# A change to a kernel

A Trainium2 kernel in raw Bass. Each change is traced through the code before it is run; then its result is given, and at the end why.

## The inputs

The reference program's inputs, by name, type and shape:

~~~text
L0_attn_a_x: float32 [4, 1024, 128]
L0_attn_a_W_kv_down: float32 [128, 128]
L0_attn_a_W_k_up: float32 [128, 128]
L0_attn_a_W_v_up: float32 [128, 128]
L0_attn_a_W_q: float32 [128, 128]
L0_attn_a_W_q_rope: float32 [128, 32]
L0_attn_a_W_k_rope: float32 [128, 32]
L0_attn_a_W_o: float32 [128, 128]
L0_attn_b_Wq: float32 [128, 128]
L0_attn_b_Wk: float32 [128, 128]
L0_attn_b_Wv: float32 [128, 128]
L0_ffn_router_w: float32 [8, 128]
L0_ffn_w1: float32 [8, 128, 512]
L0_ffn_b1: float32 [8, 512]
L0_ffn_w2: float32 [8, 512, 128]
L0_ffn_b2: float32 [8, 128]
~~~

## The kernel

This version passes the check below. Parts that the changes do not touch are left out, as marked.

~~~python
from contextlib import ExitStack
import concourse.bass as bass
from concourse import mybir
F32 = mybir.dt.float32
BF16 = mybir.dt.bfloat16
F32R = mybir.dt.float32r
I32, U32 = mybir.dt.int32, mybir.dt.uint32
ALU = mybir.AluOpType
ACT = mybir.ActivationFunctionType
AX = mybir.AxisListType
P = 128
B, T, D = 4, 1024, 128
NC = T // P
HALF = 512
NHALF = T // HALF
CPH = HALF // P
HD = 8
GH = 4
NG = D // HD // GH
STEPS = B * NG
DR = 32
NE, HID = 8, 512
# ... lines 23 to 31 left out
PRIME = 2
# ... lines 33 to 36 left out
def mk_program(nc, x_in, w_kv_down, w_k_up, w_v_up, w_q, w_q_rope, w_k_rope, w_o, wq_b, wk_b, wv_b,
               router_w, w1, b1, w2, b2, cos2, sin2, out):
    ctx = ExitStack()
    with ctx:
# ... lines 41 to 46 left out
        def sem(name, primed=True):
            names[0] += 1
            if primed and spare_sems:
                made = spare_sems.pop()
            else:
                made = ctx.enter_context(nc.semaphore(f"{name}_{names[0]}"))
            (fresh if primed else bare).append(made)
            return made
# ... lines 55 to 68 left out
        ident = sb("ident", [P, P])
# ... lines 70 to 72 left out
        wa = sb("wa", [P, 5, D])
# ... lines 74 to 84 left out
        y_all = v_all
# ... lines 86 to 105 left out
        bank = [pb(f"bank{i}") for i in range(4)]
# ... lines 107 to 112 left out
        def load():
# ... lines 114 to 116 left out
            with nc.Block() as block:
                @block.sync
                def _(e):
# ... lines 120 to 141 left out
                def _(e):
# ... lines 143 to 172 left out
                def _(e):
# ... lines 174 to 180 left out
                def _(e):
# ... lines 182 to 216 left out
        class Norm:
            def __init__(self, buf):
                self.xn_buf = [buf(f"xn{i}", [P, NC, D]) for i in range(2)]
                self.xnT_buf = [buf(f"xnT{i}", [P, T]) for i in range(2)]
                self.stats, self.lnv = buf("stats", [P, B * NC, 6]), buf("lnv", [P, 5, B * NC])
                self.var, self.std = sem("ln_var"), sem("ln_std")
                self.xn, self.tr, self.ev = sem("ln_xn"), sem("ln_tr"), sem("ln_ev")
                self.ch = sem("ln_chain")
# ... lines 225 to 247 left out
            def vector(self, e, b, par):
                e.wait_ge(self.tr, PRIME + (b - 1) * NHALF)
                for c in range(NC):
                    at = bass.ds(b * NC + c, 1)
                    ins = e.tensor_scalar(self.xn_buf[par][:, c, :], x_sb[:, at, :].rearrange("p o d -> p (o d)"),
                                          self.lnv[:, 2, at], self.lnv[:, 0, at], ALU.subtract, ALU.mult)
                    if c % CPH == CPH - 1:
                        ins.then_inc(self.xn, 1)
            def tensor(self, e, b, par):
                for h in range(NHALF):
                    e.wait_ge(self.ev, PRIME + (b - 1) * NHALF + h + 1)
                    e.wait_ge(self.xn, PRIME + b * NHALF + h + 1)
                    for c in range(CPH):
                        ins = e.transpose(bank[h][:, c * P:(c + 1) * P], self.xn_buf[par][:, h * CPH + c, :], ident[:, :])
                    ins.then_inc(self.tr, 1)
# ... lines 263 to 268 left out
        def project(latent, ahead_of):
            buf, give_back = of_phase()
            ln = Norm(buf)
            two = range(2)
# ... lines 273 to 286 left out
            with nc.Block() as block:
                @block.tensor
                def _(e):
# ... lines 290 to 328 left out
                def _(e):
# ... lines 330 to 366 left out
                def _(e):
                    ln.vector_stats(e)
                    ln.vector(e, 0, 0)
                    def body(b, par, ahead):
# ... lines 371 to 383 left out
                        if latent:
                            for h in range(NHALF):
# ... lines 386 to 391 left out
                                e.tensor_tensor(rot[h][:, 0, :], rot[h][:, 1, :], rot[h][:, 2, :], ALU.add).then_inc(s_rr, 1)
# ... lines 393 to 397 left out
                def _(e):
# ... lines 399 to 408 left out
                def _(e):
# ... lines 410 to 433 left out
        class CausalStacks:
            NBUF = 3
            def __init__(self, buf):
                self.q, self.k = [], []
                self.s_one = sem("causal_ones", False)
                self.s_in = [[sem(f"causal_stack{i}{J}", False) for J in range(NHALF)] for i in range(self.NBUF)]
                self.grow(buf)
# ... lines 441 to 467 left out
        def attend_causal(stacks, results):
            scale = float((HD + DR) ** -0.5)
            LEAD, NBUF = 27, stacks.NBUF
            FIRST, SECOND = 8, 16
            NP = FIRST + SECOND
            LAST = STEPS * NP
# ... lines 474 to 480 left out
            s_oev, s_ot, s_y, s_ych = sem("o_ev"), sem("o_turned"), sem("y"), sem("y_chain")
# ... lines 482 to 486 left out
            vst = [buf(f"vst{i}", [P, NC, GH, 32]) for i in range(2)]
            pT = buf("pT", [P, NPB, HALF])
            mx = [buf(f"mx{i}", [P, GH * CPH]) for i in range(2)]
            mx2 = [buf(f"mx2{i}", [P, 2, GH * CPH]) for i in range(2)]
# ... lines 491 to 504 stand in the diff
                s, n = divmod(t, NP)
                return 2 * s + (n >= FIRST)
            def unit(u):
                H = half_of(u // 2)
                kc, j = divmod(u - 2 * begins(H), GH)
                return H // 2, H % 2, kc, j, max(0, (kc - H % 2 * CPH) * P)
            def score_at(w):
                G = half_of(w)
                n = w - begins(G)
                if G % 2 == 0:
                    j, c = divmod(n, 2)
                    return G, j, [(2 * c, 0, (2 * c + 1) * P, True), (2 * c + 1, 0, (2 * c + 2) * P, True)]
                j, c = divmod(n, CPH)
                return G, j, [(c, 0, HALF, False), (c, 1, (c + 1) * P, True)]
            def spare_of(w):
                G, j, sides = score_at(w)
                return next((side * HALF + HALF - P for side, (_, _, width, _) in enumerate(sides) if width < HALF), None)
# ... lines 522 to 534 left out
            with nc.Block() as block:
                @block.tensor
                def _(e):
# ... lines 538 to 542 left out
                    def score(w, side):
                        G, j, sides = score_at(w)
                        c, kh, width, diag = sides[side]
                        at, col = G // 2 % NBUF, side * HALF
# ... lines 547 to 552 left out
                    def turn_max(w):
                        G, col = turns[w]
                        return e.transpose(wide[w % 2][0:2 * GH * CPH, col:col + P], mx2[G % 2][:, :, :].rearrange("p i m -> p (i m)"),
                                           ident[:, :])
                    def weigh(quad, half):
                        for i in range(GH):
# ... lines 559 to 561 left out
                            qs = slice(mid, HALF) if half else slice(q0, mid)
                            ins = e.matmul(bank[2 + J][32 * j:32 * (j + 1), qs], vst[s % 2][:, kc, j, :], pT[:, u % NPB, qs],
                                           start=(kc == 0 and half == 0), stop=(kc == (J + 1) * CPH - 1 and half == 1),
# ... lines 565 to 574 stand in the diff
                                e.wait_ge(s_row[H % 2], (H // 2 + 1) * 16)
                            if u >= 2:
                                e.wait_ge(s_p, PRIME + u - 1)
                            t_score(u)
                        if scores:
                            if w == begins(half_of(w)):
                                e.wait_ge(stacks.s_in[w // NP % NBUF][half_of(w) % 2], stacks.loaded(w // NP))
# ... lines 582 to 596 left out
                        if w == LAST + 2:
                            e.wait_ge(s_m2, PRIME + 2 * STEPS)
                            e.wait_ge(s_sf, LAST - 1)
                            turn_max(LAST).then_inc(s_s, 1)
                        if 0 <= t - 3 < LAST and t % 2:
# ... lines 602 to 604 left out
                            if (t - 3) % NP == 0:
                                e.wait_ge(s_vs, PRIME + (t - 3) // NP + 1)
                            if t - 3 == begins(half_of(t - 3)) and half_of(t - 3) >= 2:
                                e.wait_ge(s_y, PRIME + half_of(t - 3) - 1)
                                if half_of(t - 3) % 2 == 0 and half_of(t - 3) // 2 - 1 in LENT:
# ... lines 610 to 614 left out
                        if t - 3 in ends:
                            H = ends[t - 3]
                            e.wait_ge(s_oev, PRIME + H + 1)
# ... lines 618 to 626 stand in the diff
                        G, col = turns[w]
# ... lines 628 to 634 stand in the diff
                            G, j, ((c, _, left, _), (d, _, right, _)) = score_at(w)
                            e.wait_ge(s_s, w + 1)
# ... lines 637 to 650 left out
                        if t - 4 in ends:
                            H = ends[t - 4]
                            e.wait_ge(s_ot, PRIME + H + 1)
                            if H >= 1:
                                e.wait_ge(s_y, PRIME + H)
                            o = bank[2 + H % 2][:, :].rearrange("p (c j r) -> p c j r", c=CPH, j=GH)
                            e.reciprocal(rsum[:, :, :, :], o[:, :, :, HD:HD + 1]).then_inc(s_ych, 1)
                            e.wait_ge(s_ych, PRIME + H + 1)
                            dst = y_all[:, H // 2 // NG, H // 2 % NG, H % 2 * CPH:(H % 2 + 1) * CPH, :]
                            e.tensor_tensor(dst.rearrange("p c (j d) -> p c j d", j=GH), o[:, :, :, 0:HD],
                                            rsum[:, :, :, :].broadcast_to([P, CPH, GH, HD]), ALU.mult).then_inc(s_y, 1)
                        if t - 2 in step_at:
                            next(steps)
                            if t - 2 in last_of:
                                e.sem_inc(s_lent, 1)
                        if t in step_at:
# ... lines 667 to 673 stand in the diff
                                q0 = unit(u)[4]
                                e.wait_ge(s_st, PRIME + u + 1)
                                if u >= NPB:
                                    e.wait_ge(s_pv, PRIME + (u // GH - 1) * GH)
                                e.activation(pT[:, u % NPB, q0:HALF], bank[u % 2][:, q0:HALF], ACT.Exp, scale=scale).then_inc(s_p, 1)
                        if t - 1 in ends:
# ... lines 680 to 683 left out
                            e.activation(o_sb[:, :], bank[2 + H % 2][:, :], ACT.Copy).then_inc(s_oev, 1)
                        if t - 2 in step_at:
                            next(steps)
                @block.gpsimd
                def _(e):
# ... lines 689 to 695 left out
                        e.memset(v[:, :, :, HD:HD + 1], 1.0).then_inc(s_vz, 1)
                        e.wait_ge(s_vz, PRIME + n + 3)
# ... lines 698 to 709 stand in the diff
                            e.wait_ge(s_p, PRIME + (quad + 1) * GH)
                            tiles = pT[:, quad * GH % NPB:quad * GH % NPB + GH, q0:q0 + P]
# ... lines 712 to 726 left out
                        if t - 4 in ends:
                            H = ends[t - 4]
                            if H % 2 and H // 2 + 2 < STEPS:
                                s = H // 2 + 2
                                e.wait_ge(s_pv, PRIME + 2 * begins(H + 1))
                                e.tensor_copy(vst[s % 2][:, :, :, 0:HD],
                                              v_all[:, s // NG, s % NG, :, :].rearrange("p c (j d) -> p c j d", j=GH)).then_inc(s_vs, 1)
                @block.sync
                def _(e):
# ... lines 736 to 739 left out
                    for s in range(STEPS - NBUF):
                        e.wait_ge(s_st, PRIME + 2 * NP * (s + 1))
                        stacks.load(e, s + NBUF)
                    for i in range(2):
                        e.wait_ge(s_row[i], STEPS * 16)
                    for b in range(2):
                        e.wait_ge(routed.xn, PRIME + 2 * (b + 1))
# ... lines 747 to 751 left out
        class PlainStacks:
            NBUF = 3
            def __init__(self, buf):
                self.q = [buf(f"q_st{i}", [P, 2, T], BF16) for i in range(self.NBUF)]
                self.k = [buf(f"k_st{i}", [P, 2, T], BF16) for i in range(self.NBUF)]
                self.s_one = sem("plain_ones", False)
                self.s_in = [sem(f"plain_stack{i}", False) for i in range(self.NBUF)]
# ... lines 759 to 765 left out
            def head_rows(self, dst, t, s, r):
                rows = qk_dram[t].rearrange("n b (g d j) t -> n (b g) d j t", g=NG, j=GH)
                which, n = [pair[t] for pair in PAIRS], 0
                while n < len(which):
# ... lines 770 to 776 left out
                    part = rows[which[n]:which[n] + (1 if step == 0 else count), s, :, 2 * r:2 * r + 2, :]
                    if step == 0:
                        part = part.broadcast_to([count, HD, 2, T])
# ... lines 780 to 789 left out
        def attend_plain(stacks, results):
            scale = float(HD ** -0.5)
            LEAD, NP, NBUF = 26, 16, stacks.NBUF
# ... lines 793 to 800 left out
            s_oev, s_ot, s_y, s_ych = sem("o_ev"), sem("o_turned"), sem("y"), sem("y_chain")
# ... lines 802 to 812 left out
            join = JoinPlain(0)
            routed = Router(buf, 0, wide[1][:, HALF:2 * HALF], wide[0][:, HALF:2 * HALF], results)
# ... lines 815 to 837 left out
            with nc.Block() as block:
                @block.tensor
                def _(e):
# ... lines 841 to 862 left out
                    steps = in_turn(join.tensor(e), routed.tensor(e))
# ... lines 864 to 914 left out
                def _(e):
                    steps = by_step(in_turn(join.vector(e), routed.vector(e)))
                    for t in range(-LEAD, LAST + 8):
# ... lines 918 to 930 left out
                        if H is not None:
                            e.wait_ge(s_ot, PRIME + H + 1)
                            if H >= 1:
                                e.wait_ge(s_y, PRIME + H)
# ... lines 935 to 938 left out
                            e.tensor_tensor(dst.rearrange("p c (j d) -> p c j d", j=GH), o[:, :, :, 0:HD],
                                            rsum[:, :, :, :].broadcast_to([P, CPH, GH, HD]), ALU.mult).then_inc(s_y, 1)
                        if t == BEGIN:
                            e.wait_ge(s_y, PRIME + 4 * NG)
                        if t >= BEGIN:
                            next(steps, None)
                    drain(steps)
                @block.scalar
                def _(e):
                    steps = in_turn(join.scalar(e), routed.scalar(e))
                    for t in range(-LEAD, LAST + 8):
                        if 0 <= t < LAST:
                            for u in (2 * t, 2 * t + 1):
# ... lines 952 to 954 left out
                                e.activation(pT[:, u % NPB, :], bank[u % 2][:, :], ACT.Exp, scale=scale).then_inc(s_p, 1)
                        H = ends_half(t, 1)
                        if H is not None:
                            e.wait_ge(s_pv, PRIME + (H + 1) * NP * 2)
                            if H >= 1:
                                e.wait_ge(s_ot, PRIME + H)
                            e.activation(o_sb[:, :], bank[2 + H % 2][:, :], ACT.Copy).then_inc(s_oev, 1)
                        G = turns_max(t)
                        if G is not None:
# ... lines 964 to 966 left out
                            e.activation(nmp[G % 2][:, :], bank[2 + G % 2][0:GH * 3 * CPH, 0:P], ACT.Copy).then_inc(s_m, 1)
                        if t >= BEGIN:
                            next(steps, None)
                    drain(steps)
                @block.gpsimd
                def _(e):
# ... lines 973 to 981 left out
                    for t in range(-LEAD, LAST + 8):
                        H = ends_half(t, 3)
                        if H is not None and H % 2 and H // 2 + 2 < STEPS:
                            s = H // 2 + 2
                            e.wait_ge(s_pv, PRIME + (H + 1) * NP * 2)
                            e.tensor_copy(vst[s % 2][:, :, :, 0:HD],
                                          v_all[:, s // NG, s % NG, :, :].rearrange("p c (j d) -> p c j d", j=GH)).then_inc(s_vs, 1)
                        G = turns_max(t)
                        if G is not None:
# ... lines 991 to 993 left out
                            whole, part = mxw[G % 2], mx3[G % 2]
                            e.tensor_copy(part[:, :, 0, :], whole[:, :, :]).then_inc(s_mch, 1)
                            e.wait_ge(s_mch, PRIME + 3 * G + 1)
                            e.tensor_tensor(mxr[:, :, :], whole[:, :, :], part[:, :, 0, :], ALU.subtract).then_inc(s_mch, 1)
                            e.wait_ge(s_mch, PRIME + 3 * G + 2)
                            e.tensor_copy(part[:, :, 1, :], mxr[:, :, :]).then_inc(s_mch, 1)
                            e.wait_ge(s_mch, PRIME + 3 * G + 3)
                            e.tensor_tensor(part[:, :, 2, :], mxr[:, :, :], part[:, :, 1, :], ALU.subtract).then_inc(s_m3, 1)
                @block.sync
                def _(e):
# ... lines 1004 to 1006 left out
                    for t in range(-LEAD, LAST + 8):
                        G = turns_max(t)
                        if G is not None:
                            e.wait_ge(s_m, PRIME + G + 1)
                            s, J = divmod(G, 2)
# ... lines 1012 to 1016 left out
                        if H is not None and H % 2 and H // 2 + NBUF < STEPS:
                            e.wait_ge(s_st, PRIME + (H + 1) * NP * 2)
                            stacks.load(e, H // 2 + NBUF)
                    for i in range(2):
                        e.wait_ge(s_row[i], PRIME + STEPS * 64)
                    for b in range(2):
                        e.wait_ge(routed.xn, PRIME + 2 * (b + 1))
                        e.dma_start(xn_dram[0][b * T:(b + 1) * T, :].rearrange("(c p) d -> p c d", p=P), routed.xn_buf[b][:, :, :]
                                    ).then_inc(s_rows, 16)
                    e.wait_ge(s_rows, PRIME + 32)
# ... lines 1027 to 1081 stand in the diff
                self.h, self.add = h, sem("added")
            def gpsimd(self, e):
                return iter(())
            def tensor(self, e):
                for b in range(2):
                    yield
            def scalar(self, e):
                for b in range(2):
                    yield
            def vector(self, e):
                for b in range(2):
                    for g in range(NG):
                        at = 2 * self.h + b
                        rows = x_sb[:, at * NC:(at + 1) * NC, g * 32:(g + 1) * 32]
                        e.tensor_tensor(rows, rows, y_all[:, at, g, :, :], ALU.add).then_inc(self.add, 1)
                    if b:
                        self.added(e)
                    yield
                    yield
            def added(self, e):
                e.wait_ge(self.add, PRIME + 2 * NG)
# ... lines 1103 to 1106 left out
        def drain(steps):
            for _ in steps:
                pass
        def in_turn(*parts):
            for part in parts:
                yield from part
        class Router:
            STEPS = 30
            def __init__(self, buf, h, side, counts, kept):
                self.h, self.side = h, side
                self.stats, self.lnv = buf(f"stats{h}", [P, 2 * NC, 6]), buf(f"lnv{h}", [P, 5, 2 * NC])
                self.xn_buf = [buf(f"xn{h}{i}", [P, NC, D]) for i in range(2)]
                self.xnT = [buf(f"xnT{h}{i}", [P, HALF]) for i in range(2)]
                self.m = buf(f"row_max{h}", [P, 2 * NC])
                self.prob = buf(f"prob{h}", [P, NC, 2, NE])
                self.byrow = buf(f"byrow{h}", [P, P])
                self.count, self.count2 = buf(f"count{h}", [P, 3], BF16), buf(f"count2{h}", [P, 2], BF16)
                self.found, self.taken = kept["found"] if kept else buf(f"found{h}", [P, 1], I32), buf(f"taken{h}", [P, 1], I32)
                self.trials, self.passes = buf(f"trials{h}", [P, 3], I32), buf(f"passes{h}", [P, 3])
                self.digit, self.tail = buf(f"digit{h}", [P, 1]), buf(f"tail{h}", [P, 8])
                self.mask, self.tie, self.scan = (buf(f"{n}{h}", [P, P]) for n in ("mask", "tie", "scan"))
                self.last_one = kept["last_one"] if kept else buf(f"last_one{h}", [P, P])
                self.gate = kept["gate"] if kept else buf(f"gate{h}", [P, P])
                self.last_tok = kept["last_tok"] if kept else buf(f"last_tok{h}", [R, 1], U32)
                self.both, self.slot, self.gres = buf(f"both{h}", [P, P]), buf(f"slot{h}", [P, P]), buf(f"gres{h}", [P, NC, R])
                self.ch, self.var, self.std = sem("chain"), sem("ln_var"), sem("ln_std")
                self.xn, self.tr, self.ev, self.lg = sem("ln_xn"), sem("ln_tr"), sem("ln_ev"), sem("logits")
                self.sub, self.exp, self.pr, self.t = sem("max_off"), sem("exp"), sem("prob"), sem("prob_turned")
                self.cnt, self.tot, self.g, self.gt = sem("counted"), sem("totalled"), sem("slots_gates"), sem("slots_gates_turned")
                self.last_sum, self.last_at = sem("last_sum"), sem("last_at")
                self.known = sem("gates_known")
                self.logits = counts[:, 0:CPH * NE].rearrange("p (c e) -> p c e", c=CPH)
                self.totals = counts[:, CPH * NE:CPH * NE + 16]
            def xn_of(self, q, c):
                return self.xn_buf[q // 2][:, (q % 2) * CPH + c, :]
            def vector(self, e):
# ... lines 1143 to 1168 left out
                e.tensor_tensor(lnv[:, 3, :], lnv[:, 1, :], lnv[:, 3, :], ALU.add).then_inc(self.var, 1)
# ... lines 1170 to 1227 left out
                e.tensor_tensor_scan(scan, tie, tie, 0.0, ALU.add, ALU.max).then_inc(self.cnt, 1)
# ... lines 1229 to 1242 left out
                e.scalar_tensor_tensor(self.slot[:, :], scan, tail[:, 4:5], mask, ALU.add, ALU.mult).then_inc(self.g, 1)
# ... lines 1244 to 1256 left out
                e.tensor_reduce(tail[:, 5:6], self.both[:, :], AX.X, ALU.add).then_inc(self.last_sum, 1)
# ... lines 1258 to 1262 left out
            def scalar(self, e):
                yield
                e.wait_ge(self.var, PRIME + 1)
                e.activation(self.lnv[:, 4, :], self.lnv[:, 3, :], ACT.Sqrt).then_inc(self.std, 1)
                yield
                for q in range(4):
                    e.wait_ge(self.tr, PRIME + q + 1)
                    e.activation(self.xnT[q % 2][:, :], self.side[:, :], ACT.Copy).then_inc(self.ev, 1)
                    yield
                    yield
                rows = self.prob.rearrange("p c b e -> p (c b e)")
                e.wait_ge(self.sub, PRIME + 1)
                e.activation(rows, rows, ACT.Exp).then_inc(self.exp, 1)
                for i in range(10, self.STEPS):
                    yield
            def tensor(self, e):
                yield
                yield
                for q in range(4):
                    e.wait_ge(self.xn, PRIME + q + 1)
                    for c in range(CPH):
                        ins = e.transpose(self.side[:, c * P:(c + 1) * P], self.xn_of(q, c), ident[:, :])
                    ins.then_inc(self.tr, 1)
                    yield
                    e.wait_ge(self.ev, PRIME + q + 1)
                    for c in range(CPH):
                        ins = e.matmul(self.logits[:, c, :], self.xnT[q % 2][:, c * P:(c + 1) * P], rwt[:, :], start=True, stop=True)
                    ins.then_inc(self.lg, 1)
                    yield
                yield
                e.wait_ge(self.pr, PRIME + 1)
                e.transpose(self.side[:, 0:P], self.prob.rearrange("p c b e -> p (c b e)"), ident[:, :]).then_inc(self.t, 1)
                yield
                for i in range(NDIGIT):
                    e.wait_ge(self.cnt, PRIME + i + 1)
                    e.matmul(self.totals[:, 0:3], same_row[:, :], self.count[:, :], start=True, stop=True).then_inc(self.tot, 1)
                    yield
                e.wait_ge(self.cnt, PRIME + NDIGIT + 1)
                e.matmul(self.totals[:, 4:6], same_row[:, :], self.count2[:, :], start=True, stop=True)
                e.matmul(self.totals[:, 6:8], row_earlier[:, :], self.count2[:, :], start=True, stop=True).then_inc(self.tot, 1)
                yield
                e.wait_ge(self.g, PRIME + 2)
                e.transpose(self.side[:, 0:P], self.slot[:, :], ident[:, :])
                e.transpose(self.side[:, P:2 * P], self.gate[:, :], ident[:, :]).then_inc(self.gt, 1)
                yield
                e.wait_ge(self.last_sum, PRIME + 1)
                e.matmul(self.totals[:, 8:9], same_rowf[:, :], self.tail[:, 5:6], start=True, stop=True).then_inc(self.tot, 1)
                yield
        def ffn(last, first_half):
            buf, give_back = of_phase()
# ... lines 1313 to 1319 stand in the diff
            gsl = [buf(f"gsl{i}", [P, NMH, 1]) for i in range(4)]
            xg = [buf(f"xg{i}", [P, NMH, D]) for i in two]
            yg = [buf(f"yg{i}", [P, NMH, D]) for i in two]
            xgT = [buf(f"xgT{i}", [P, HALF]) for i in two]
            hT = buf("hT", [P, KH, HALF])
            xl, xlT = [buf(f"xl{h}", [R, D]) for h in two], [buf(f"xlT{h}", [P, 2, NE]) for h in two]
            hl, ylT = buf("hl", [P, KH, 2]), [buf(f"ylT{h}", [P, NC, 2, NE]) for h in two]
            yl_blk = [buf(f"yl_blk{h}", [P, 4, D]) for h in two]
            s_base, s_w, s_rows = [sem(f"base_out{h}") for h in two], [sem(f"weights{ex}") for ex in range(NE)], sem("rows_out")
            s_pick, s_pk, s_f, s_fch, s_ix, s_gk = (sem(n) for n in ("picks", "picks_read", "slot_facts", "facts_chain", "indices", "gates"))
            s_g = [sem(f"gathered{i}", False) for i in two]
            s_gl = [sem(f"last_gathered{h}", False) for h in two]
            s_sc = [sem(f"added{b}", False) for b in two]
            s_tr, s_xev, s_h, s_a = sem("turned"), sem("turned_ev"), sem("hidden"), sem("gelu")
            s_y, s_yev, s_yl = sem("expert_out"), sem("gated"), sem("last_out")
            s_lt, s_ltev, s_ylT, s_ylr, s_blk = (sem(n) for n in ("last_turned", "last_ev", "last_kept", "last_by_row", "last_blocks"))
            s_fin, s_add = sem("bias"), sem("bias_added")
            s_back, s_out = [sem(f"back{h}") for h in two], sem("out")
# ... lines 1338 to 1340 left out
            y_ps = bank[2]
# ... lines 1342 to 1352 left out
            with nc.Block() as block:
                @block.sync
                def _(e):
# ... lines 1356 to 1383 left out
                def _(e):
# ... lines 1385 to 1399 left out
                    def scatter(n):
# ... lines 1401 to 1403 left out
                        for b in two:
                            if n >= 1:
                                e.wait_ge(s_sc[b], 32 * n)
                            for m in (2 * b, 2 * b + 1):
                                e.indirect_dma_start(acc_dram[n // NE], bass.IndirectOffsetOnAxis(ap=idx[n % 4][:, m:m + 1], axis=0),
                                                     yg[n % 2][:, m, :], None, compute_op=ALU.add).then_inc(s_sc[b], 16)
                    drain(join.gpsimd(e))
                    e.wait_ge(s_primed, 1 + last)
# ... lines 1412 to 1422 left out
                def _(e):
# ... lines 1424 to 1435 left out
                    def turn_last(h):
                        e.wait_ge(s_gl[h], 16)
                        e.wait_ge(s_xev, PRIME + h * NE)
                        e.transpose(bank[0][:, 0:R], xl[h][:, :], ident[0:R, 0:R]).then_inc(s_lt, 1)
                        e.wait_ge(s_ltev, PRIME + h + 1)
                    def turn_out(h):
                        e.wait_ge(s_ylT, PRIME + h + 1)
                        e.transpose(yl_ps, ylT[h].rearrange("p c b e -> p (c b e)"), ident[:, :]).then_inc(s_ylr, 1)
# ... lines 1444 to 1453 left out
                                 start=False, stop=True, tile_position=(2 * R * r, 0), skip_group_check=True).then_inc(s_fin, 1)
                    e.wait_ge(s_primed, 1 + last)
# ... lines 1456 to 1462 stand in the diff
                        h, ex = divmod(n, NE)
                        if ex == 0:
# ... lines 1465 to 1467 left out
                        for m in range(NMH):
                            ins = e.transpose(bank[0][:, m * P:(m + 1) * P], xg[n % 2][:, m, :], ident[:, :])
# ... lines 1470 to 1478 left out
                        for k in range(KH):
                            tile_free(n * TILES + k)
# ... lines 1481 to 1488 stand in the diff
                            read_slots(NE)
                        if n == NE:
# ... lines 1491 to 1498 left out
                        for m in range(NMH):
                            for k in range(KH):
# ... lines 1501 to 1508 stand in the diff
                        if n == NE:
                            e.wait_ge(s_blk, PRIME + 1)
# ... lines 1511 to 1522 left out
                @block.scalar
                def _(e):
# ... lines 1525 to 1531 stand in the diff
                        if ex == 0:
                            e.wait_ge(s_lt, PRIME + h + 1)
                            e.activation(xlT[h].rearrange("p b e -> p (b e)"), bank[0][:, 0:R], ACT.Copy).then_inc(s_ltev, 1)
# ... lines 1535 to 1537 left out
                        e.activation(xgT[n % 2][:, :], bank[0][:, :], ACT.Copy).then_inc(s_xev, 1)
                        advance(other, n, 0)
                        for k in range(KH):
                            if k == 0:
                                e.wait_ge(s_y, PRIME + n)
# ... lines 1543 to 1545 left out
                        if n == 0:
                            drain(added)
# ... lines 1548 to 1557 left out
                def _(e):
# ... lines 1559 to 1568 left out
                    def index(n):
# ... lines 1570 to 1573 left out
                        e.tensor_tensor(idxf[:, :], fsb[:, :, 0], fsb[:, :, 1], ALU.add).then_inc(s_fch, 1)
                        e.tensor_tensor(gpart[:, :], fsb[:, :, 2], fsb[:, :, 3], ALU.add).then_inc(s_fch, 1)
                        if n >= 4:
                            for b in two:
# ... lines 1578 to 1580 left out
                        e.tensor_tensor(gsl[n % 4][:, :, 0], gpart[:, :], fsb[:, :, 4], ALU.add).then_inc(s_gk, 1)
                    def blocks(h):
                        e.wait_ge(s_yl, PRIME + NE * (h + 1))
                        e.tensor_copy(ylT[h][:, :, :, :], ylT_ps.rearrange("p e (o b) -> p o b e", o=1).broadcast_to([P, NC, 2, NE])
# ... lines 1585 to 1590 left out
                    def add_bias(h, q):
                        e.wait_ge(s_back[h], PRIME + 32)
                        e.wait_ge(s_fin, PRIME + 4 * h + q + 1)
                        rows = x_sb[:, h * 2 * NC:(h + 1) * 2 * NC, :].rearrange("p (b r c) d -> p r c b d", b=2, c=2)[:, q]
                        e.tensor_tensor(rows, fin_bank[h][q].rearrange("p (c b d) -> p c b d", c=2, b=2), rows, ALU.add).then_inc(s_add, 1)
                    other, added = by_step(half[1].vector(e)), by_step(join.vector(e))
                    pick(0)
# ... lines 1598 to 1604 stand in the diff
                    for n in range(UNITS):
                        h, ex = divmod(n, NE)
                        advance(other, n, 0)
# ... lines 1608 to 1611 left out
                        elif n == NE:
                            index(NE + 1)
                            pick(NE + 2)
                            index(NE + 2)
# ... lines 1616 to 1624 stand in the diff
                        if n == 0:
                            drain(added)
                        advance(other, n, 2)
                        advance(other, n, 3)
                        if n == 6:
                            drain(other)
                        e.wait_ge(s_y, PRIME + n + 1)
                        if n >= 2:
                            for b in two:
                                e.wait_ge(s_sc[b], 32 * (n - 1))
                        e.wait_ge(s_gk, PRIME + n + 1)
                        e.tensor_tensor(yg[n % 2][:, :, :], y_ps[:, :].rearrange("p (m d) -> p m d", m=NMH),
                                        gsl[n % 4][:, :, :].broadcast_to([P, NMH, D]), ALU.mult).then_inc(s_yev, 1)
# ... lines 1638 to 1644 left out
        misc, side = wide[1][:, 0:HALF], wide[1][:, HALF:2 * HALF]
        load()
        buf, give_back = of_phase()
        causal_stacks = CausalStacks(buf)
        project(True, causal_stacks)
        routed = attend_causal(causal_stacks, kept)
        give_back()
        ffn(False, routed)
        buf, give_back = of_phase()
        plain_stacks = PlainStacks(buf)
        project(False, plain_stacks)
        routed = attend_plain(plain_stacks, kept)
# ... lines 1657 to 1667 left out
def kernel(**inputs):
# ... lines 1669 to 1675 left out
    for name, a in named:
        arrays[f"in_{name}"] = a
        args.append(nc.dram_tensor(f"in_{name}", a.shape, mybir.dt.from_np(a.dtype), kind="ExternalInput").ap())
    args.append(nc.dram_tensor("out_0", (B, T, D), F32, kind="ExternalOutput").ap())
# ... lines 1680 to 1682 left out
~~~

## The check

Each version is built for the chip and then run in the instruction-level simulator with its race detector on. The run must end, and the outputs must be finite and agree with the reference within bounds. A version can fail by a data race, a semaphore race, a deadlock, NaN or inf, wrong values, a read of memory that it has not written, or a refusal by the build. The simulator fills memory that was never written with NaN and refuses most reads of bytes that still belong to an earlier tile.

## Change 1, to the kernel above

~~~diff
--- before.py
+++ after.py
@@ -491,14 +491,21 @@
             nmp = [buf(f"nmp{i}", [2 * GH * CPH, P], F32R) for i in range(2)]
             o_sb = buf("o_sb", [P, HALF])
             rsum = buf("rsum", [P, CPH, GH, 1])
-            join = JoinProjected(buf, 0, bank[2][:, :], bank[2][:, :], True)
-            routed = Router(buf, 0, bank[2][:, :], bank[2][:, HALF - 2 * CPH * NE:HALF], results)
+            stage = [buf(f"stage{i}", [P, NC, D]) for i in range(2)]
+            stT = [buf(f"stT{i}", [P, HALF]) for i in range(2)]
+            lent = bank[2][:, :]
+            joins = []
+            for b in range(3):
+                joins.append(JoinProjected(b, stage[b % 2], stT, lent, lent, joins[-1] if joins else None))
+            routed = Router(buf, 0, lent, lent[:, HALF - 2 * CPH * NE:HALF], results)
             s_rows, s_lent = sem("rows_out"), sem("bank_lent", False)
-            LENT = {8: (13, 15, 17, 19, 21, 23), 9: (13, 15, 17, 19), 10: (13, 15, 17, 19, 21, 23), 11: (13, 15, 17, 21, 23),
-                    12: (13, 15, 17, 19, 21, 23), 13: (13, 15, 17, 19, 21, 23), 14: (13, 15, 17, 19, 21)}
+            LENT = {8: (13, 15, 17, 19, 21, 23), 9: (13, 15, 17, 19, 21, 23), 10: (13, 15, 17, 19, 21, 23), 11: (13, 15, 19, 21, 23),
+                    12: (13, 15, 17, 19, 21, 23), 13: (13, 15, 17, 19, 21, 23), 14: (13, 15, 19), 15: (13, 15, 17, 19)}
             step_at = [NP * s + at for s, ats in LENT.items() for at in ats]
             last_of = {NP * s + ats[-1] for s, ats in LENT.items()}
-            assert len(step_at) == join.STEPS + routed.STEPS
+            steps_of = lambda part: in_turn(part(joins[0]), part(joins[1]), part(routed), part(joins[2]))
+            staged_at = {8 * NP + 5: 0, 8 * NP + 9: 1, 13 * NP + 5: 2}
+            assert len(step_at) == 3 * JoinProjected.STEPS + routed.STEPS
             def begins(H):
                 return H // 2 * NP + H % 2 * FIRST
             def half_of(t):
@@ -565,10 +572,13 @@
                                            tile_position=(0, 32 * j), skip_group_check=True)
                             if half:
                                 ins.then_inc(s_pv, 1)
-                    steps = in_turn(join.tensor(e), routed.tensor(e))
+                    steps = steps_of(lambda part: part.tensor(e))
                     for t in range(-LEAD, LAST + 10):
                         w, u = t + LEAD, 2 * t
                         tiles, scores = 0 <= t < LAST, w < LAST
+                        if t - 2 in step_at:
+                            e.wait_ge(s_y, PRIME + 2 * ((t - 2) // NP) + 1)
+                            next(steps)
                         if tiles:
                             H = half_of(t)
                             if t == begins(H):
@@ -618,9 +628,6 @@
                             for c in range(CPH):
                                 ins = e.transpose(bank[2 + H % 2][:, c * P:(c + 1) * P], o_sb[:, c * P:(c + 1) * P], ident[:, :])
                             ins.then_inc(s_ot, 1)
-                        if t - 1 in step_at:
-                            e.wait_ge(s_y, PRIME + 2 * ((t - 1) // NP) + 1)
-                            next(steps)
                 @block.vector
                 def _(e):
                     def keep_max(w):
@@ -628,7 +635,7 @@
                         if G >= 2:
                             e.wait_ge(s_row[G % 2], G // 2 * 16)
                         e.tensor_copy(nmp[G % 2][:, :], wide[w % 2][0:2 * GH * CPH, col:col + P]).then_inc(s_m, 1)
-                    steps = in_turn(join.vector(e), routed.vector(e))
+                    steps = steps_of(lambda part: part.vector(e))
                     for t in range(-LEAD, LAST + 10):
                         w = t + LEAD
                         if w < LAST:
@@ -667,7 +674,7 @@
                             next(steps)
                 @block.scalar
                 def _(e):
-                    steps = in_turn(join.scalar(e), routed.scalar(e))
+                    steps = steps_of(lambda part: part.scalar(e))
                     for t in range(-LEAD, LAST + 10):
                         if 0 <= t < LAST:
                             for u in (2 * t, 2 * t + 1):
@@ -698,12 +705,15 @@
                     for s in range(2):
                         e.tensor_copy(vst[s][:, :, :, 0:HD], v_all[:, s // NG, s % NG, :, :].rearrange("p c (j d) -> p c j d", j=GH)
                                       ).then_inc(s_vs, 1)
-                    staging = join.gpsimd(e)
+                    staging = iter(())
                     for t in range(-LEAD, LAST + 10):
-                        if t == 8 * NP + 5:
-                            e.wait_ge(s_y, PRIME + 4 * NG)
-                        if t >= 8 * NP + 5:
-                            next(staging, None)
+                        if t in staged_at:
+                            b = staged_at[t]
+                            e.wait_ge(s_y, PRIME + 2 * NG * (b + 1))
+                            if b >= 2:
+                                e.wait_ge(joins[0].t, PRIME + joins[b - 2].n + 2)
+                            staging = joins[b].gpsimd(e)
+                        next(staging, None)
                         if t % 2 == 0 and 2 <= t <= LAST and at_diagonal(t // 2 - 1):
                             quad = t // 2 - 1
                             q0 = unit(quad * GH)[4]
@@ -1027,55 +1037,52 @@
             give_back()
             return routed
         class JoinProjected:
-            STEPS = 8
-            def __init__(self, buf, h, turned, out, shared):
-                self.h, self.turned, self.out, self.shared = h, turned, out, shared
-                self.stage = buf(f"stage{h}", [P, 2, NC, D])
-                self.stT = [buf(f"stT{h}{i}", [P, HALF]) for i in range(2)]
-                self.g = sem(f"staged{h}", False)
-                self.t, self.ev, self.mm, self.add = sem("turned"), sem("turned_ev"), sem("o_proj"), sem("added")
+            STEPS = 4
+            def __init__(self, b, stage, stT, turned, out, after=None):
+                self.b, self.stage, self.stT, self.turned, self.out = b, stage, stT, turned, out
+                self.n = after.n + 2 if after else 0
+                self.g = after.g if after else sem("staged", False)
+                self.t, self.ev = (after.t, after.ev) if after else (sem("turned"), sem("turned_ev"))
+                self.mm, self.add = (after.mm, after.add) if after else (sem("o_proj"), sem("added"))
             def gpsimd(self, e):
-                for b in range(2):
-                    for g in range(NG):
-                        e.tensor_copy(self.stage[:, b, :, g * 32:(g + 1) * 32], y_all[:, 2 * self.h + b, g, :, :]).then_inc(self.g, 1)
-                        yield
+                for g in range(NG):
+                    e.tensor_copy(self.stage[:, :, g * 32:(g + 1) * 32], y_all[:, self.b, g, :, :]).then_inc(self.g, 1)
+                    yield
             def tensor(self, e):
-                for q in range(4):
-                    b, hh = divmod(q, 2)
-                    e.wait_ge(self.g, NG * (b + 1))
-                    if q >= 1 and self.shared:
-                        e.wait_ge(self.add, PRIME + q)
+                for q in range(2):
+                    if q == 0:
+                        e.wait_ge(self.g, NG * (self.n // 2 + 1))
+                    else:
+                        e.wait_ge(self.add, PRIME + self.n + q)
                     for c in range(CPH):
-                        ins = e.transpose(self.turned[:, c * P:(c + 1) * P], self.stage[:, b, hh * CPH + c, :], ident[:, :])
+                        ins = e.transpose(self.turned[:, c * P:(c + 1) * P], self.stage[:, q * CPH + c, :], ident[:, :])
                     ins.then_inc(self.t, 1)
                     yield
-                    e.wait_ge(self.ev, PRIME + q + 1)
-                    if q >= 1:
-                        e.wait_ge(self.add, PRIME + q)
+                    e.wait_ge(self.ev, PRIME + self.n + q + 1)
                     for c in range(CPH):
-                        ins = e.matmul(self.out[:, c * P:(c + 1) * P], self.stT[q % 2][:, c * P:(c + 1) * P], wa[:, 4, :],
+                        ins = e.matmul(self.out[:, c * P:(c + 1) * P], self.stT[q][:, c * P:(c + 1) * P], wa[:, 4, :],
                                        start=True, stop=True)
                     ins.then_inc(self.mm, 1)
                     yield
             def scalar(self, e):
-                for q in range(4):
-                    e.wait_ge(self.t, PRIME + q + 1)
-                    e.activation(self.stT[q % 2][:, :], self.turned[:, :], ACT.Copy).then_inc(self.ev, 1)
+                for q in range(2):
+                    e.wait_ge(self.t, PRIME + self.n + q + 1)
+                    e.activation(self.stT[q][:, :], self.turned[:, :], ACT.Copy).then_inc(self.ev, 1)
                     yield
                     yield
             def vector(self, e):
-                for q in range(4):
-                    yield
-                    yield
-                    yield
-                    e.wait_ge(self.mm, PRIME + q + 1)
-                    at = self.h * 2 * NC + q * CPH
+                for q in range(2):
+                    yield
+                    yield
+                    yield
+                    e.wait_ge(self.mm, PRIME + self.n + q + 1)
+                    at = self.b * NC + q * CPH
                     rows = x_sb[:, at:at + CPH, :]
                     e.tensor_tensor(rows, self.out[:, :].rearrange("p (c d) -> p c d", c=CPH), rows, ALU.add).then_inc(self.add, 1)
-                    e.wait_ge(self.add, PRIME + q + 1)
+                    e.wait_ge(self.add, PRIME + self.n + q + 1)
                     yield
             def added(self, e):
-                e.wait_ge(self.add, PRIME + 4)
+                e.wait_ge(self.add, PRIME + self.n + 2)
         class JoinPlain:
             STEPS = 2
             def __init__(self, h):
@@ -1313,7 +1320,7 @@
             two = range(2)
             w1b, w2b = buf("w1b", [P, NE, HID]), buf("w2b", [P, NE, KH, D])
             half = [first_half, Router(buf, 1, side, bank[1], None)]
-            join = JoinPlain(1) if last else JoinProjected(buf, 1, bank[1], side, False)
+            join = JoinPlain(1) if last else JoinProjected(3, buf("stage", [P, NC, D]), [buf(f"stT{i}", [P, HALF]) for i in two], bank[1], side)
             picks = [[buf(f"picks{i}{b}", [P, NC, 2 * P], BF16) for b in two] for i in two]
             fsb, idxf, gpart = buf("fsb", [P, NMH, NFACT]), buf("idxf", [P, NMH]), buf("gpart", [P, NMH])
             idx = [buf(f"idx{i}", [P, NMH], U32) for i in range(4)]
@@ -1456,7 +1463,7 @@
                     other, added = half[1].tensor(e), join.tensor(e)
                     next(added)
                     read_slots(0)
-                    for _ in range(4):
+                    for _ in range(2):
                         next(added, None)
                     read_slots(1)
                     for n in range(UNITS):
@@ -1481,8 +1488,7 @@
                             e.matmul(tile_bank[(n * TILES + k) % 2], w1b[:, ex, k * P:(k + 1) * P], xgT[n % 2][:, :],
                                      start=True, stop=True).then_inc(s_h, 1)
                         if n == 0:
-                            for _ in range(2):
-                                next(added, None)
+                            drain(added)
                             read_slots(2)
                         advance(other, n, 1)
                         if n == NE - 1:
@@ -1501,8 +1507,6 @@
                                 ins = e.matmul(y_ps[:, m * P:(m + 1) * P], hT[:, k, m * P:(m + 1) * P],
                                                w2b[:, ex, k, :], start=(k == 0), stop=(k == KH - 1))
                             if m == 1:
-                                if n == 0:
-                                    drain(added)
                                 advance(other, n, 2)
                         ins.then_inc(s_y, 1)
                         e.wait_ge(s_a, PRIME + n * TILES + KH + 1)
@@ -1525,7 +1529,7 @@
                     e.wait_ge(s_primed, 1 + last)
                     other = half[1].scalar(e)
                     added = join.scalar(e)
-                    for _ in range(5):
+                    for _ in range(3):
                         next(added, None)
                     for n in range(UNITS):
                         h, ex = divmod(n, NE)
@@ -1598,7 +1602,7 @@
                     next(added)
                     index(0)
                     pick(1)
-                    for _ in range(6):
+                    for _ in range(3):
                         next(added, None)
                     index(1)
                     pick(2)
@@ -1616,9 +1620,6 @@
                             pick(NE + 3)
                         elif n + 2 < UNITS and not NE <= n + 2 <= NE + 1:
                             index(n + 2)
-                        if n == 0:
-                            for _ in range(2):
-                                next(added, None)
                         advance(other, n, 1)
                         if n + 3 < UNITS and not NE <= n + 3 <= NE + 3:
                             pick(n + 3)
~~~

### Trace

1. The hunks in order.
 - `attend_causal` setup: two `stage` buffers `[P, NC, D]`, two `stT`, `lent = bank[2]`, three chained `JoinProjected`, a new `LENT`, `steps_of`, `staged_at`.
 - Tensor: the step call moves from `t - 1` at the end of an iteration to `t - 2` at the start.
 - Vector and scalar: the generators come from `steps_of`.
 - Gpsimd: staging is started per batch, with waits on `s_y` and, for b = 2, on `joins[0].t`.
 - `JoinProjected`: one batch per object, offset `n`, semaphores shared through `after`, changed waits in `tensor`.
 - `ffn`: join number 3 with its own `stage` and `stT`; fewer `next(added)` calls on tensor, scalar and vector; the tensor drain moved.

2. Step count. The new `LENT` holds 6+6+6+5+6+6+3+4 = 42. The assert needs 3*4 + 30 = 42. It holds.

3. Does the moved tensor call change order? The old call ran at the end of iteration a+1, the new one at the start of iteration a+2. Nothing stands between those points on the queue, and both wait for `PRIME + 2 * (a // NP) + 1`. The order is identical.

4. Placement of the generators. Steps 0..3 are join 0, 4..7 join 1, 8..37 the router, 38..41 join 2. Step window 8 has steps 0..5, window 9 has 6..11, window 14 has 35..37, window 15 has 38..41. Each transpose/matmul pair of a join stays in one window: (4,5) in window 8 and (6,7) in window 9. The printed router tensor pairs (2,3), (4,5), (6,7), (8,9) also stay whole, since window 9 ends at router step 3 and window 10 at router step 9. The router's vector lines are mostly left out.

5. Staging on gpsimd. b = 0 at t = 197 waits `s_y >= PRIME + 8`, b = 1 at t = 201 waits `PRIME + 16`, b = 2 at t = 317 waits `PRIME + 24`. By t = 201, halves 0..15 of batches 0 and 1 are complete or soon will be, so the wait can be met. Four trips each take t = 197..200, 201..204 and 317..320. `stage[0]` is reused by b = 2 after `joins[0].t >= PRIME + 0 + 2`, which is both transposes of join 0. That closes the overwrite.

6. Semaphore values. `n` is 0, 2, 4. `g` reaches 4, 8, 12, and the tensor waits for `NG * (n // 2 + 1)` = 4, 8, 12. `t`, `ev`, `mm` and `add` each rise by 2 per join, and the waits use `PRIME + self.n + q + 1`. The counts fit.

7. `stT[q]` reuse. Join 1's activation into `stT[0]` waits for `t >= PRIME + 3`. That transpose stands behind join 0's matmuls on the tensor queue. The Trainium skill (TensorE: Matmul & The Clock Gate) says matmuls start and complete in program order, so the old reads are over. Closed.

8. Bank 2 inside one join. Transposes go to `turned` = bank[2], scalar copies them out, the matmul waits for `ev`, and writes `out` = bank[2]. The vector add then reads it. For q = 1 the next transposes wait for `self.add >= PRIME + self.n + 1`. Closed for q = 1.

9. Bank 2 between joins: what holds join 1's q = 0 transposes until join 0's q = 1 add has read the bank? The old code had `if q >= 1 and self.shared: e.wait_ge(self.add, PRIME + q)` for all of q = 1..3, covering the batch boundary at q = 2. The new code for q = 0 has only `e.wait_ge(self.g, NG * (self.n // 2 + 1))`. For join 1 that is `g >= 8`, raised by gpsimd around t = 204 from copies of `y_all`. It has no link to `add`.

10. The actual positions. Window 8 steps are at 205, 207, 209, 211, 213, 215.
 - Step 3 (join 0, q = 1 matmul) is on tensor at t = 213. The vector generator has made calls at each a and a+2, so its eighth call, at t = 213, does `wait_ge(self.mm, PRIME + 2)` and the `tensor_tensor` reading bank[2].
 - Step 4 (join 1, q = 0 transposes) is on tensor at the start of t = 215, since a = 213.
 Its waits are `s_y >= PRIME + 17` and `g >= 8`. Half 16's `s_y` increment is at vector t = 192 + 12 = 204, before the add.

11. Can another wait order the two indirectly? Both are in window 8, so `s_lent` does not stand between them: it is raised only at `t - 2 in last_of`, t = 217. `s_p` comes from scalar, which waits for `s_st` and not the vector add. `s_row` is waited at `t == begins(H)`, and the next such t is 216. The score buffers `wide[w % 2]` alternate, and the printed tail `e.wait_ge(s_sf, LAST - 1)` for reuse of `wide[0]` indicates a lag of two. Tensor iteration 214 scores w = 241, so with that lag it needs the vector's read of w = 239, in vector iteration 212. The add is in vector iteration 213, behind it. The exact score waits are in lines 582 to 596, left out; the printed lag does not cover the add.

12. What the overlap means. The tensor engine may write bank[2] while VectorE still reads it, on all partitions. The Trainium skill (PSUM — Partial Sum Buffer) says a TensorE write against a VectorE read of one bank and quadrant raises a collision, and is not arbitrated. The vector's own `wait_ge(self.add, ...)` holds only the vector. This is an unordered write after read.

13. Other q = 0 entries. Join 2 follows the router, whose last window is 14. Tensor at the start of half 30 waits for `s_lent` since 14 is in `LENT`, so the router's uses of the bank are over, and join 2 enters after `s_y >= PRIME + 31`, the vector's last read of half 30's output. The first join of window 8 enters after `s_y >= PRIME + 17`, the vector's last read of half 16's output. Both close. After window 15 no further even half weighs into bank[2].

14. `ffn`. Tensor calls 1 + 2 + drain give q0 transposes, q0 matmul, q1 transposes, q1 matmul. Scalar's three calls run both copies. Vector's 1 + 3 calls reach the q0 add before `index(1)`, and the q1 transposes wait for that add, ahead of `read_slots(1)`. The q1 matmul precedes `read_slots(2)` on tensor, so no cycle shows. `g >= 4` is met by `drain(join.gpsimd(e))`. `tile_bank` and `tile_free` are left out, so bank[1] there cannot be followed to the end.

15. Weighing. Counts, staging and the ffn sequence hold as far as printed. The fault that stands is the bank[2] reuse from join 0 to join 1: the add wait was lost at the object boundary. The positions two iterations apart make the read likely finished in time, so values may well be right, but a race detector looks for order and the printed lines give none. The forecast is a data race on bank[2]. The residual doubt lies in the omitted tensor waits of lines 582 to 596.

Verdict before the run: it fails with a data race (chance of passing: 17 in 100).

### Result

The version failed with a data race.

~~~text
PsumBankConflict: PSUM bank conflict (core 0): PE WRITE(bank2) and the earlier DVE READ(bank2) both use PSUM bank 2, partitions 0-31, and nothing orders them: the earlier instruction is DVE instruction #520 and engine PE is only synchronized with DVE instructions through #517.
Prior Instruction I-7229 : DVE TensorTensor wait:S[o_proj_60]>=4 out=[dt.float32@x_sb_set+512:[[4096, 128], [1, 512]]] in=[dt.float32@bank2_set:[[512, 128], [1, 512]], dt.float32@x_sb_set+512:[[4096, 128], [1, 512]]] op=AluOpType.add  update:S[added_61]++1
Current Instruction I-4048 :  PE Matmult wait:S[staged_57]>=8 out=[dt.float32@bank2_set:[[512, 128], [1, 128]]] in=[dt.float32@ident_set:[[128, 128], [1, 128]], dt.float32@stage1_56_set:[[1024, 128], [1, 128]]] start_tensor_calc=True stop_tensor_calc=True is_transpose=True tile_size=(128, 128) tile_position=(0, 0) 
~~~

## Trying a fix

Step 9 found it. The PE transpose from `stage1` waiting only for `staged` >= 8 is join 1's first; the DVE TensorTensor waiting for `o_proj` >= 4 is join 0's second add. PE knows DVE through #517, not #520. The transpose needs `added` >= PRIME + 2.

~~~diff
--- before.py
+++ after.py
@@ -1053,5 +1053,5 @@
                     if q == 0:
                         e.wait_ge(self.g, NG * (self.n // 2 + 1))
-                    else:
+                    if self.n + q >= 1:
                         e.wait_ge(self.add, PRIME + self.n + q)
                     for c in range(CPH):
~~~

Join 1 now waits for `self.add` >= 4, which join 0's second add supplies; join 2 waits for 6, already due by then. The add stands in vector iteration 213 and needs the matmul of tensor iteration 213, while the new wait stands at 215, so no cycle shows. Joins with `n` = 0 keep a free entry. What remains is a second fault hidden so far, in window 15 or in `ffn`, where bank uses are partly left out. Chance of passing: 77 in 100.

The patched version passed the check.

The pass confirms that the wait orders the reused bank, and it cures the fault. Only the overlap that raced is given up. The third join's wait and the untouched `ffn` join were not tested alone, and the patched version was not run on a chip. In the try, "waiting only for `staged` >= 8" is too strong: step 10 names `s_y >= PRIME + 17`, also waited for first.

## Why change 1 failed

The deciding rule comes from the Trainium skill's PSUM page: a TensorE write beside a VectorE read in one bank and quadrant collides, unarbitrated. Before the change, one loop over q = 0..3 waited for `self.add` at each q >= 1 when `shared`, so the batch boundary at q = 2 was held too. A chip would be exposed whenever the two overlap; how often is not run.

The trace in hindsight. The forecast was right. Step 9 decided it, and step 10 named the pair that the message prints. Step 6 gives one form for all the waits, but the wait on `add` before the q = 1 transposes is for `PRIME + self.n + q`, as step 8 has it. Step 11 rested partly on the left-out score waits and on a lag inferred from `e.wait_ge(s_sf, LAST - 1)`; the message settles that doubt, since PE was ordered short of the add. Step 13 leaned on the left-out body under the `in LENT` test, and step 14 left `tile_free` open. The patched version leaves the `ffn` join's waits as they were and gives join 2 only a wait on join 1's older adds, so its pass speaks for both, in the simulator only.

To carry over. When one loop over a shared PSUM bank is split into chained objects, check that each object's first write is still ordered after the previous object's last read, because a guard on q >= 1 gives no wait at the new boundary.
